# A change to a kernel

A Trainium2 kernel in raw Bass. Each change is traced through the code before it is run; then its result is given, and at the end why.

## The inputs

From the reference program:

~~~python
kernel_name = 'mk_macaron_d1_jaxref_r4_7f045b'
~~~

The reference program's inputs, by name, type and shape:

~~~text
L0_attn_hidden: float32 [8, 1024, 256]
L0_attn_Wk: float32 [64, 256]
L0_attn_Wv: float32 [64, 256]
L0_attn_Wq: float32 [64, 256]
L0_attn_Wo: float32 [256, 64]
L0_attn_ckw: float32 [64, 4]
L0_attn_ckb: float32 [64]
L0_attn_cvw: float32 [64, 4]
L0_attn_cvb: float32 [64]
L0_attn_cqw: float32 [64, 4]
L0_attn_cqb: float32 [64]
L0_attn_mW1: float32 [64, 64]
L0_attn_mW2: float32 [64, 64]
L0_attn_aW: float32 [64, 256]
L0_attn_ab: float32 [64]
L0_attn_eW: float32 [64, 256]
L0_attn_eb: float32 [64]
L0_attn_tW: float32 [64, 256]
L0_attn_tb: float32 [64]
L0_attn_norm_g: float32 [256]
L0_attn_gW: float32 [256, 256]
L0_attn_gb: float32 [256]
L0_ffn_gate_w: float32 [256, 8]
L0_ffn_w1: float32 [8, 256, 1024]
L0_ffn_w2: float32 [8, 1024, 256]
~~~

## The kernel

This version passes the check below. Parts that the changes do not touch are left out, as marked.

~~~python
from contextlib import ExitStack
import concourse.bass as bass
from concourse import mybir
F32 = mybir.dt.float32
F32R = mybir.dt.float32r
BF16 = mybir.dt.bfloat16
I32 = mybir.dt.int32
ALU = mybir.AluOpType
ACT = mybir.ActivationFunctionType
AX = mybir.AxisListType
P = 128
B, S, H = 8, 1024, 256
D = 64
CH = 128
NCH = S // CH
TOK = B * S
NT = TOK // P
KH = H // P
E, F, CAP = 8, 1024, 320
SLOTS = E * CAP
ST = SLOTS // P
PAIRS = E // 2
PT = ST // PAIRS
TURNS = (PT + 1) // 2
KF = F // P
# ... lines 26 to 29 left out
BW = B * CH
class Semaphores(dict):
    def __init__(self, nc, ctx, prefix):
        self.nc, self.ctx, self.prefix = nc, ctx, prefix
# ... lines 34 to 36 left out
def bc(ap, shape):
    return ap.broadcast_to(shape)
class Router:
    def __init__(self, nc, sems, ctx, ps, t, name, tiles, blocks):
        def sb(n, shape, dt=F32):
            return ctx.enter_context(nc.sbuf_tensor(f"{name}_{n}", shape, dt))
        self.nc, self.t, self.tiles, self.blocks = nc, t, tiles, blocks
        n = tiles
        self.mask, self.totals, self.running = (sb(k, [P, E, n + 1]) for k in ("mask", "totals", "running"))
        self.hit, self.onehot = sb("hit", [P, n, E]), sb("onehot", [P, n, E], BF16)
        self.place = sb("place", [P, E, n])
        self.top, self.rank, self.pos, self.over, self.slot = (
            sb(k, [P, n]) for k in ("top", "rank", "pos", "over", "slot"))
        self.slot_i, self.row_i, self.col_i = (sb(k, [P, n], I32) for k in ("slot_i", "row_i", "col_i"))
        self.row, self.col = sb("row", [P, n], BF16), sb("col", [P, n], BF16)
        self.row_hot = sb("row_hot", [P, n // 2, P, 2], BF16)
        self.col_hot = sb("col_hot", [P, n // 2, 3, ST, 2], BF16)
        self.found, self.empty = sb("found", [P, 3, ST]), sb("empty", [P, ST])
        self.token = sb("token", [P, ST])
        self.table = ps[:, 2, 0:3 * ST]
        self.counts = [(ps[:, 1, 0:E * n], ps[:, 3, 0:E * n])] if blocks == 1 else [
            (ps[:, b, 0:E * n], ps[:, b, E * n:2 * E * n]) for b in (3, 0)]
        self.chain, self.onehot_ready, self.counts_ready = sems["dve_done"], sems["onehot_ready"], sems["counts_ready"]
        self.col_hot_ready, self.row_hot_ready, self.table_ready = (
# ... lines 61 to 75 stand in the diff
        v.tensor_reduce(top[:], lg, AX.X, ALU.max).then_inc(chain, 1)
        dve.wait_ge(chain, c + 1)
        v.tensor_tensor(hit[:], lg, bc(top[:].unsqueeze(2), [P, n, E]), ALU.is_equal).then_inc(chain, 1)
        dve.wait_ge(chain, c + 2)
        v.tensor_tensor(hit[:], hit[:], bc(t["rank_of_expert"][:].unsqueeze(1), [P, n, E]), ALU.mult).then_inc(chain, 1)
        dve.wait_ge(chain, c + 3)
        v.tensor_reduce(rank[:], hit[:], AX.X, ALU.max).then_inc(chain, 1)
        dve.wait_ge(chain, c + 4)
# ... lines 84 to 89 stand in the diff
        v.tensor_tensor_scan(self.running[:].rearrange("p e n -> p (e n)"), self.mask[:].rearrange("p e n -> p (e n)"),
                             self.totals[:].rearrange("p e n -> p (e n)"), 0.0, ALU.mult, ALU.add).then_inc(chain, 1)
# ... lines 92 to 112 left out
    def hots(self, dve, q):
        v, t, n = self.nc.vector, self.t, self.tiles
        hot, rows, pairs, shape = self.col_hot, self.row_hot, n // 2, [P, n // 2, ST, 2]
        two = t["iota_two"][:].rearrange("p (r i) -> p r i", i=2)
# ... lines 117 to 132 left out
        v, t, chain, c = self.nc.vector, self.t, self.chain, self.START + self.LINKS * self.blocks
# ... lines 134 to 160 left out
def route(nc, sems, ctx, ps, t, name, weights):
    router = Router(nc, sems, ctx, ps, t, name, NT, 1)
    with nc.Block() as block:
        @block.sync
        def _(sp):
            for u in Weights.UNITS:
                weights.load(sp, 0, u)
        @block.scalar
        def _(act):
            weights.first_high(act)
        @block.gpsimd
        def _(pool):
            pool.wait_ge(router.index_ready, 1)
# ... lines 174 to 183 stand in the diff
            router.tabulate(pe, 0)
class Weights:
    UNITS = ("up", 0), ("up", 1), ("down", 0), ("down", 1)
    def __init__(self, nc, ctx, sems, t, name, rows_dram, passes_before):
        def sb(n, unit, dt):
# ... lines 189 to 197 stand in the diff
        self.high_done = {u: sems[f"high_done_{u[0]}{u[1]}"] for u in self.UNITS}
        self.low_done = {u: sems[f"low_done_{u[0]}{u[1]}"] for u in self.UNITS}
    def load(self, sp, g, u):
        dram = self.t["w1" if u[0] == "up" else "w2"]
        sp.dma_start(self.raw[u][:], dram[bass.ds(g * 2 + u[1], 1), :, :].rearrange("o (k p) n -> p (o k) n", p=P)
                     ).then_inc(self.loaded[u], 16)
    def gather(self, g):
        for i in range(PT):
            j = g * PT + i
            self.nc.gpsimd.indirect_dma_start(self.rows[:, j, :], None, self.rows_dram,
                                              bass.IndirectOffsetOnAxis(self.t["gather_index"][:, j:j + 1], 0),
                                              bounds_check=TOK - 1, oob_is_err=False).then_inc(self.gathered[i], 16)
    def first_high(self, act):
        for u in self.UNITS:
            act.wait_ge(self.loaded[u], 16)
# ... lines 213 to 218 stand in the diff
    def sem(n):
        return sems[n]
    def sb(n, shape, dt=F32):
        return ctx.enter_context(nc.sbuf_tensor(f"{name}_{n}", shape, dt))
    UP, DOWN = Weights.UNITS[0:2], Weights.UNITS[2:4]
    rows, gathered, before = weights.rows, weights.gathered, weights.passes_before * PAIRS
# ... lines 225 to 239 left out
    TILES = range(0, 2), range(2, 3), range(3, PT)
    FIRST = TILES[1].stop
# ... lines 242 to 263 left out
    scattered = sem("pool_dma_scattered")
    YS = [[(0, 0, P, 0), (1, 0, P, P), (2, 0, D, 2 * P)], [(2, D, D, 0), (3, 0, P, P), (4, 0, P, 2 * P)]]
    NY = len(YS[0])
    with nc.Block() as block:
        @block.sync
        def _(sp):
            for s in spent.values() if spent else ():
# ... lines 271 to 282 stand in the diff
                pool.wait_ge(var_done, nth + 1)
                nc.gpsimd.tensor_tensor(rstd[:, n], var_eps[:, n], t["minus_half"][:, n], ALU.pow).then_inc(rstd_done, 1)
            def power(g):
                power_of(g + 1, slice(0, PT))
            def scatter(g):
                for i in range(PT):
                    j = g * PT + i
                    pool.wait_ge(y_read, 2 * NY * g + (i + 1 if i < 2 else i + 2))
                    nc.gpsimd.indirect_dma_start(result_dram,
                                                 bass.IndirectOffsetOnAxis(t["scatter_index"][:, j:j + 1], 0),
                                                 rows[:, j, :], None,
                                                 bounds_check=TOK - 1, oob_is_err=False).then_inc(scattered, 16)
            power_of(0, slice(0, FIRST))
# ... lines 296 to 321 stand in the diff
                    v.bn_aggr(moments[:, i, :], stats[:, i, :]).then_inc(moments_done, 1)
                dve.wait_ge(moments_done, PT * g + tiles.stop)
                n = slice(tiles.start, tiles.stop)
                v.tensor_scalar(var_eps[:, n], moments[:, n, 1], LN_EPS, None, ALU.add).then_inc(var_done, 1)
# ... lines 326 to 336 left out
            def split_turned(g, i):
                dve.wait_ge(turned_copied, TURNS * g + i + 1)
                n = slice(TILES[i].start * P, TILES[i].stop * P)
                v.tensor_tensor(normedT_low[:, :, n], normedT[:, :, n], normedT_high[:, :, n].bitcast(F32),
                                ALU.subtract).then_inc(turned_split, 1)
            def shifted_logits(g):
                dve.wait_ge(logits_done, g + 1)
                v.tensor_copy(lg[:], ps[:, 5, 0:PT * E].rearrange("p (i e) -> p i e", e=E)).then_inc(lg_copied, 1)
# ... lines 345 to 347 left out
                v.tensor_tensor(lg[:], lg[:], bc(lmax[:].unsqueeze(2), [P, PT, E]),
                                ALU.subtract).then_inc(lg_shifted, 1)
            def probability(g, first):
# ... lines 351 to 355 left out
                v.reciprocal(prob[:], den[:]).then_inc(inv_done, 1)
                dve.wait_ge(inv_done, g + 1)
# ... lines 358 to 367 stand in the diff
                                       hidden_high[i][:, f, i * D:].bitcast(F32), ALU.max,
                                       ALU.subtract).then_inc(relu_split, 1)
            def finish(g, i, j):
                tile, p0, n, _ = YS[i][j]
                dve.wait_ge(y_done[i], NY * g + j + 1)
                r = rows[p0:p0 + n, bass.ds(g * PT + tile, 1), :].rearrange("p o h -> p (o h)")
# ... lines 374 to 386 stand in the diff
            def pair(g, first, last):
                for f in range(KF):
# ... lines 389 to 409 stand in the diff
                        low_piece(g + 1, UP[1], f)
# ... lines 411 to 415 left out
                for f in range(KF // 2):
                    low_piece(g + 1, DOWN[0], f)
                for j in range(NY):
                    finish(g, 1, j)
                    split_turned(g + 1, j)
# ... lines 421 to 442 stand in the diff
            pair(PAIRS - 1, False, True)
        @block.scalar
        def _(act):
            s = nc.scalar
            def high_piece(g, u, f):
                if f == 0:
                    act.wait_ge(weights.loaded[u], 16 * g + 16)
                if u[0] == "up":
                    act.wait_ge(up_done[u[1]], KF * (g - 1) + f + 1)
                elif f == 0:
                    act.wait_ge(y_done[u[1]], NY * g)
                s.copy(weights.piece(weights.high, u, f), weights.piece(weights.raw, u, f)
                       ).then_inc(weights.high_done[u], 1)
            def turned_tiles(g, i, first):
                if i == 0 and not first:
                    act.wait_ge(up_done[1], KF * g)
                act.wait_ge(turned, TURNS * g + i + 1)
                n = slice(TILES[i].start * P, TILES[i].stop * P)
                src = ps[:, i % 2, 0:KH * (n.stop - n.start)].rearrange("p (k c) -> p k c", k=KH)
                s.copy(normedT[:, :, n], src)
                s.copy(normedT_high[:, :, n], src).then_inc(turned_copied, 1)
# ... lines 464 to 466 left out
            def relu(g, i, f, first):
                if f == 0 and not first:
                    act.wait_ge(y_done[i], NY * g)
                act.wait_ge(up_done[i], KF * g + f + 1)
                s.activation(hidden_high[i][:, f, i * D:], ps[:, 2 + (KF * i + f) % 3, 0:CAP],
                             ACT.Relu).then_inc(relu_done, 1)
            def pair(g, first, last):
                for f in range(KF):
# ... lines 475 to 477 left out
                    if not first:
                        high_piece(g, DOWN[1], f)
                for f in range(KF):
                    relu(g, 1, f, first)
                    if f == 2:
# ... lines 483 to 488 stand in the diff
                    for f in range(KF):
                        high_piece(g + 1, DOWN[0], f)
                    for i in range(TURNS):
# ... lines 492 to 499 stand in the diff
            pair(PAIRS - 1, False, True)
        @block.tensor
        def _(pe):
# ... lines 503 to 516 left out
            def turn(g, i, first):
                tiles = TILES[i]
# ... lines 519 to 527 left out
            def up(g, i, first):
# ... lines 529 to 541 left out
            def down(g, i, j, first):
# ... lines 543 to 549 left out
                _, p0, n, c0 = YS[i][j]
# ... lines 551 to 572 left out
def first_route(nc, sems, moe, ctx, ps, t, xT_dram, weights, x_copy, x_copied):
    def sem(n):
        return sems[n]
    def sb(n, shape, dt=F32):
        return ctx.enter_context(nc.sbuf_tensor(f"first_{n}", shape, dt))
    GROUP, BLOCK, FLIGHT, WIDE = 8, 32, 4, 32
    GROUPS, BLOCKS, PER = NT // GROUP, NT // BLOCK, BLOCK // GROUP
    router = Router(nc, moe, ctx, ps, t, "first", BLOCK, BLOCKS)
    xt = [sb(f"xt{i}", [P, KH, GROUP * P]) for i in range(FLIGHT)]
    along = [sb(f"along{i}", [P, 2, P]) for i in range(2)]
    stage, mean, gate_wide = sb("stage", [P, 4, P]), sb("mean", [P, E]), sb("gate_wide", [P, KH, WIDE])
    def logits_of(q):
        return ps[:, 4 + 2 * q:6 + 2 * q, :].rearrange("p a (n c) -> p (a n) c", c=WIDE)[:, :, 0:E]
    gate_loaded, consts = sem("gate_loaded"), sem("consts")
    loaded = [sem(f"loaded{i}") for i in range(FLIGHT)]
    mean_done, prepared = sem("mean_done"), sem("prepared")
    made, copied, placed = sem("made"), sem("copied"), sem("placed")
    loads = [(t["ident"][:], t["d_ident"]), (stage[:, 0, :], t["d_upper"]), (stage[:, 1, :], t["d_ones"]),
             (stage[:, 2, :], t["d_iota"]), (t["rank_of_expert"][:], t["d_rank"]), (t["partition"][:], t["d_partition"])]
    with nc.Block() as block:
        @block.sync
        def _(sp):
            sp.dma_start(t["gate_w"][:], t["d_gate_w"].rearrange("(k p) e -> p k e", p=P)).then_inc(gate_loaded, 16)
            sp.dma_start(stage[:, 3, :], t["d_mean_w"]).then_inc(gate_loaded, 16)
            for i in range(GROUPS):
                if i >= FLIGHT:
                    sp.wait_ge(made, i - FLIGHT + 1)
                sp.dma_start(xt[i % FLIGHT][:], xT_dram[:, i * GROUP * P:(i + 1) * GROUP * P].rearrange("(k p) n -> p k n", p=P)
                             ).then_inc(loaded[i % FLIGHT], 16)
            for u in Weights.UNITS:
                weights.load(sp, 0, u)
            sp.dma_start(x_copy[0][0], x_copy[1][0]).then_inc(x_copied, 16)
        @block.scalar
        def _(act):
            for dst, src in loads:
                act.dma_start(dst, src).then_inc(consts, 16)
            for i in range(GROUPS):
                act.wait_ge(made, i + 1)
                if i >= 2:
                    act.wait_ge(placed, i - 1)
                nc.scalar.copy(along[i % 2][:].rearrange("p h c -> p (h c)"), ps[:, i % 2, 0:2 * P]).then_inc(copied, 1)
            weights.first_high(act)
        @block.gpsimd
        def _(pool):
            pool.wait_ge(router.index_ready, 1)
            weights.gather(0)
        @block.vector
        def _(dve):
            v = nc.vector
            v.memset(gate_wide[:], 0.0).then_inc(prepared, 1)
            v.memset(t["minus_half"][:], -0.5).then_inc(prepared, 1)
            dve.wait_ge(mean_done, 1)
            v.tensor_copy(mean[:], ps[:, 3, 0:E]).then_inc(prepared, 1)
            dve.wait_ge(prepared, 3)
            v.tensor_tensor(gate_wide[:, :, 0:E], t["gate_w"][:], bc(mean[:].unsqueeze(1), [P, KH, E]),
# ... lines 628 to 634 stand in the diff
            v.tensor_copy(t["iota_bf"][:], stage[:, 2, :]).then_inc(prepared, 1)
            v.tensor_copy(t["iota_two"][:].rearrange("p (r i) -> p r i", i=2),
                          bc(stage[:, 2, :].unsqueeze(2), [P, P, 2])).then_inc(prepared, 1)
            dve.wait_ge(prepared, 9)
            for q in range(BLOCKS):
                dve.wait_ge(placed, PER * (q + 1))
# ... lines 641 to 646 stand in the diff
            def products(i):
                pe.wait_ge(loaded[i % FLIGHT], 16 * (i // FLIGHT) + 16)
                if i >= 2:
                    pe.wait_ge(copied, i - 1)
                x = xt[i % FLIGHT][:].rearrange("p k (h j c) -> p k h j c", h=2, c=P)
                for k in range(KH):
                    for j in range(4):
                        last = mm(ps[j * WIDE:(j + 1) * WIDE, i % 2, 0:2 * P].rearrange("p (h c) -> p h c", h=2),
                                  gate_wide[:, k, :], x[:, k, :, j, :], start=(k == 0), stop=(k == KH - 1))
                last.then_inc(made, 1)
            def place(i):
                pe.wait_ge(copied, i + 1)
                for h in range(2):
                    at = i % 2 * 2 + h
                    last = nc.tensor.transpose(ps[:, 4 + i // 2, at * P:(at + 1) * P], along[i % 2][:, h, :], t["ident"][:])
                last.then_inc(placed, 1)
            pe.wait_ge(gate_loaded, 32)
            for k in range(KH):
                last = mm(ps[:, 3, 0:E], stage[:, 3, :], t["gate_w"][:, k, :], start=(k == 0), stop=(k == KH - 1))
            last.then_inc(mean_done, 1)
            pe.wait_ge(prepared, 4)
            products(0)
            pe.wait_ge(consts, 16 * len(loads))
            place(0)
            for i in range(1, GROUPS):
                products(i)
                place(i)
                if i == PER:
                    router.count(pe, 0)
            router.tabulate(pe, 0)
# ... lines 677 to 707 stand in the diff
        return ctx.enter_context(nc.sbuf_tensor(f"att_{n}", shape, dt))
    def two(n, shape):
# ... lines 710 to 722 stand in the diff
    raw_kv, raw_q = sb("raw_kv", [P, B, TAPS - 1 + CH]), sb("raw_q", [P, B, TAPS - 1 + CH])
    keep, eta = sb("keep", [P, B, CH]), sb("eta", [P, B, CH])
    mom = sb("mom", [P, B, CH])
# ... lines 726 to 730 left out
    zeros = sb("zeros", [P, CH])
    Q, QAB = sb("Q", [P, B, CH]), sb("QAB", [P, B, CH])
    KV = two("KV", [P, B, CH])
# ... lines 734 to 742 stand in the diff
    squares = sb("squares", [P, 3, B, D])
# ... lines 744 to 747 left out
    hid2, hid2_ab = (sb(n, [P, B, CH]) for n in ("hid2", "hid2_ab"))
    sig_h2 = P2 = hid2
# ... lines 750 to 756 stand in the diff
    var_done, n_clipped, powered = sem("var_done"), sem("n_clipped"), sem("powered")
# ... lines 758 to 782 left out
    x_v = x_dram.rearrange("(b c t) h -> c t b h", b=B, t=CH)
# ... lines 784 to 790 stand in the diff
    paired = DD[:, 0, :].rearrange("p (s n) -> p s n", n=CH)
    def pair_of(s):
        return [(slice(q * D, (q + 1) * D), s // 2 * HALF + 2 * q + s % 2) for q in range(2)]
    with nc.Block() as block:
        @block.sync
        def _(sp):
            def load_res(c):
# ... lines 798 to 806 stand in the diff
                sp.wait_ge(x2_stored, 16 * c + 16)
                sp.wait_ge(x2_turned, 2 * c + 2)
                load_res(c + 1)
            sp.wait_ge(x2_ready, 2 * NCH - 1)
            sp.wait_ge(x2_late, 1)
            store(NCH - 1)
            sp.wait_ge(x2_stored, 16 * NCH)
        @block.gpsimd
        def _(pool):
            g = nc.gpsimd
            def prep(c, very_first):
# ... lines 818 to 822 left out
                g.tensor_tensor(MIX[:, :, 0:D], bc(fold[:].unsqueeze(1), [P, B, D]),
                                bc(AB[:, :, CH - 1:CH], [P, B, D]), ALU.mult).then_inc(mix_ready, 1)
                g.tensor_tensor(MIX[:, :, D:P], bc(fold_low[:].unsqueeze(1), [P, B, D]),
                                bc(carry[:, :, CH - 1:CH], [P, B, D]), ALU.mult).then_inc(mix_ready, 1)
            def hidden(c, par, first):
# ... lines 828 to 831 left out
                g.tensor_tensor(hid_m[:], bc(hid[:].unsqueeze(2), [P, B, 2, D]),
                                bc(ENDS[par][:].unsqueeze(3), [P, B, 2, D]), ALU.mult).then_inc(hid_m_ready, 1)
# ... lines 834 to 842 stand in the diff
                g.tensor_tensor(rstd[:, n], var_eps[:, n], t["minus_half"][:, n], ALU.pow).then_inc(rstd_done, 1)
# ... lines 844 to 857 left out
            def residual(c, par, h):
# ... lines 859 to 862 left out
                g.tensor_tensor(x_res[:, n, :], x_res[:, n, :], GATE[par][:, n, :], ALU.add).then_inc(x2_ready, 1)
# ... lines 864 to 890 left out
        @block.vector
# ... lines 892 to 906 stand in the diff
                dve.wait_ge(stats_done, B * c + batches.stop)
# ... lines 908 to 914 left out
            def stats_of(c):
                dve.wait_ge(x_loaded, 16 * c + 16)
                dve.wait_ge(x_normed, B * c)
                moments_of(c, range(B))
            def first_stats():
                dve.wait_ge(x_loaded, 16)
                moments_of(0, range(0, HALF))
                dve.wait_ge(x_loaded_late, 16)
# ... lines 923 to 936 left out
            def tap(c, lane, n):
                y, x, w, done = lane
# ... lines 939 to 996 left out
            def gates(c, par, pairs, first):
                if not first:
                    dve.wait_ge(x2_ready, 2 * c - 2)
                for i in pairs:
                    dve.wait_ge(gate_made, 4 * c + i + 1)
                    src = A if i % 2 else BB
# ... lines 1003 to 1075 left out
            def gated_output(c, par, h, src=DD):
                dve.wait_ge(o_rs_ready, 2 * c + h + 1)
                src = src.rearrange("p a (b n) -> p (a b) n", n=H)
# ... lines 1079 to 1158 left out
            step(NCH - 1, 1, False, True, norm_too=False)
            logits(NCH - 1)
# ... lines 1161 to 1171 stand in the diff
                for h, src in enumerate((A, BB)):
                    act.wait_ge(x_turned, 2 * c + h + 1)
                    if h and load:
                        act.dma_start(x_norm[:], step_of(x_v, c + 1)).then_inc(x_loaded, 16)
                    s.copy(xT_high[:, :, h * HW:(h + 1) * HW], src).then_inc(x_turned_copied, 1)
# ... lines 1177 to 1187 left out
            def kv_projection(c):
                act.wait_ge(halo_kv, c + 1)
                act.wait_ge(kv_made, c + 1)
                s.copy(raw_kv[:, :, TAPS - 1:], wide(A)).then_inc(kv_copied, 1)
# ... lines 1192 to 1289 left out
            def step(c, par, first, last, load=True, final=False):
# ... lines 1291 to 1320 left out
                if not last:
                    keys(c + 1, False, final)
# ... lines 1323 to 1329 stand in the diff
            turned(0, True)
            kv_projection(0)
# ... lines 1332 to 1349 left out
        def _(pe):
# ... lines 1351 to 1391 left out
            def gates(c, pairs, logits_too):
                for i in pairs:
                    dst = A if i % 2 else BB
# ... lines 1395 to 1472 left out
            def new_state(c, par):
# ... lines 1474 to 1477 left out
                for b in range(B):
                    dst = wide(C)[:, b, :]
# ... lines 1480 to 1489 left out
            def gram(n):
                pe.wait_ge(consts, 16 * len(loads))
                pe.wait_ge(w2_copied, n + 1)
                for b in range(B):
                    w2 = read_w[D:P, b, D:P]
# ... lines 1495 to 1610 left out
def build(nc, d):
    with ExitStack() as sems, ExitStack() as first_sems, ExitStack() as whole:
        def keep(n, shape, dt=F32):
            return whole.enter_context(nc.sbuf_tensor(n, shape, dt))
        ps = whole.enter_context(nc.psum_tensor("ps", [P, 8, 512], F32))
        t = {
            "ident": keep("ident", [P, P]), "partition": keep("partition", [P, 1]),
            "rank_of_expert": keep("rank_of_expert", [P, E]), "gate_w": keep("gate_w", [P, KH, E]),
            "gate_c": keep("gate_c", [P, KH, E]),
            "upper": keep("upper", [P, P], BF16), "iota_bf": keep("iota_bf", [P, P], BF16),
# ... lines 1621 to 1627 stand in the diff
        x1 = nc.dram_tensor("x1", (TOK, H), F32, kind="Internal").ap()
        first = Semaphores(nc, first_sems, "first_")
# ... lines 1630 to 1636 stand in the diff
            with ExitStack() as ctx:
                first_route(nc, first, moe, ctx, ps[:], t, d["xT"], weights, x_copy, x_copied)
            with ExitStack() as ctx:
                experts(nc, moe, ctx, ps[:], t, "moe1", weights, x1, (x_copy[0][1], x_copy[1][1]), x_copied,
# ... lines 1641 to 1653 stand in the diff
                route(nc, moe, ctx, ps[:], t, "route2", weights)
            with ExitStack() as ctx:
                experts(nc, moe, ctx, ps[:], t, "moe2", weights, d["out"])
def kernel(**inputs):
# ... lines 1658 to 1666 left out
    low = np.arange(P) >= D
# ... lines 1668 to 1696 left out
~~~

## The check

Each version is built for the chip and then run in the instruction-level simulator with its race detector on. The run must end, and the outputs must be finite and agree with the reference within bounds. A version can fail by a data race, a semaphore race, a deadlock, NaN or inf, wrong values, a read of memory that it has not written, or a refusal by the build. The simulator fills memory that was never written with NaN and refuses most reads of bytes that still belong to an earlier tile. The race detector takes semaphore waits and drains, with what follows from them, as order. Queue order serves between TensorE's matmuls and transposes, except in the row-tile case below; on another engine it does not order a compute instruction's write after an earlier compute instruction's read, whatever the distance. It also counts as data races, when nothing orders them, two engines on one PSUM bank and 32-partition quadrant, reads included; two matmuls from different row tiles of one tiling mode into one bank and quadrant; and two Pool instructions in which different Q7 cores both read or both write the same 16 partitions, the cores being counted from each operand's start partition. A wait on an engine's compute instruction covers its earlier compute instructions. Most reads of SBUF or PSUM bytes last written under another tensor's name are refused, padding included.

## Change 1, to the kernel above

~~~diff
--- before.py
+++ after.py
@@ -61,15 +61,16 @@
             sems["col_hot_ready"], sems["row_hot_ready"], sems["table_ready"])
         self.index_ready = sems["index_ready"]
     START, LINKS = 2, 18
-    def start(self, dve):
+    def start(self, dve, c):
         v = self.nc.vector
         v.memset(self.mask[:], 1.0).then_inc(self.chain, 1)
-        dve.wait_ge(self.chain, 1)
+        dve.wait_ge(self.chain, c + 1)
         v.memset(self.mask[:, :, 0:1], 0.0)
         v.memset(self.totals[:, :, 0:1], 0.0).then_inc(self.chain, 1)
-        dve.wait_ge(self.chain, 2)
+        dve.wait_ge(self.chain, c + 2)
     def slots(self, dve, q, lg):
-        v, t, n, c, chain = self.nc.vector, self.t, self.tiles, self.START + self.LINKS * q, self.chain
+        v, t, n, chain = self.nc.vector, self.t, self.tiles, self.chain
+        c = self.START * (q > 0) + self.LINKS * q
         top, hit, rank, onehot, place, pos, over, slot = (
             self.top, self.hit, self.rank, self.onehot, self.place, self.pos, self.over, self.slot)
         cum, tot = self.counts[q]
@@ -84,6 +85,9 @@
         v.tensor_tensor(onehot[:], hit[:], bc(rank[:].unsqueeze(2), [P, n, E]),
                         ALU.is_equal).then_inc(self.onehot_ready, 1)
         v.tensor_scalar(slot[:], rank[:], -float(CAP), float(E * CAP) - 1.0, ALU.mult, ALU.add).then_inc(chain, 1)
+        if q == 0:
+            self.start(dve, 5)
+            c = self.START
         dve.wait_ge(self.counts_ready, q + 1)
         v.tensor_copy(self.totals[:, :, 1:], tot.rearrange("p (e n) -> p e n", e=E)).then_inc(chain, 1)
         dve.wait_ge(chain, c + 6)
@@ -174,10 +178,10 @@
             weights.gather(0)
         @block.vector
         def _(dve):
-            router.start(dve)
             router.slots(dve, 0, t["logits"][:])
             router.hots(dve, 0)
             router.indices(dve)
+            weights.first_low(dve)
         @block.tensor
         def _(pe):
             router.count(pe, 0)
@@ -189,9 +193,9 @@
             shape = [P, KH, F] if unit[0] == "up" else [P, KF, H]
             return ctx.enter_context(nc.sbuf_tensor(f"{name}_{n}_{unit[0]}{unit[1]}", shape, dt))
         self.nc, self.t, self.rows_dram, self.passes_before = nc, t, rows_dram, passes_before
-        self.rows = ctx.enter_context(nc.sbuf_tensor(f"{name}_rows", [P, ST, H], F32))
+        self.rows = t["rows"]
         self.gathered = [sems[f"pool_dma_gathered_{i}"] for i in range(PT)]
-        self.raw = {u: sb("raw", u, F32) for u in self.UNITS}
+        self.raw = t["raw"]
         self.high = {u: sb("high", u, F32R) for u in self.UNITS}
         self.low = {u: sb("low", u, F32R) for u in self.UNITS}
         self.loaded = {u: sems[f"loaded_{u[0]}{u[1]}"] for u in self.UNITS}
@@ -213,6 +217,15 @@
             for f in range(KF):
                 self.nc.scalar.copy(self.piece(self.high, u, f), self.piece(self.raw, u, f)
                                     ).then_inc(self.high_done[u], 1)
+    def low_piece(self, dve, g, u, f):
+        dve.wait_ge(self.high_done[u], KF * g + f + 1)
+        self.nc.vector.tensor_tensor(self.piece(self.low, u, f), self.piece(self.raw, u, f),
+                                     self.piece(self.high, u, f).bitcast(F32),
+                                     ALU.subtract).then_inc(self.low_done[u], 1)
+    def first_low(self, dve):
+        for u in self.UNITS[0:3]:
+            for f in range(KF):
+                self.low_piece(dve, 0, u, f)
     def piece(self, w, u, f):
         return w[u][:, :, f * P:(f + 1) * P] if u[0] == "up" else w[u][:, f:f + 1, :]
 def experts(nc, sems, ctx, ps, t, name, weights, result_dram, x_copy=None, copied=None, later=None, spent=None):
@@ -271,12 +284,23 @@
                 sp.sem_clear(s)
             for i in range(PT):
                 sp.wait_ge(gathered[i], 16 * (before + 1))
-            for dst, src in later.loads if later else ():
-                sp.dma_start(dst, src).then_inc(later.loaded, 16)
-            with sp.Fori(1, PAIRS) as g:
-                for u in Weights.UNITS:
+            def units(g, some):
+                for u in some:
                     sp.wait_ge(weights.low_done[u], g * KF)
                     weights.load(sp, g, u)
+            units(1, UP)
+            if x_copy is not None:
+                sp.dma_start(*x_copy).then_inc(copied, 16)
+            units(1, DOWN)
+            with sp.Fori(2, PAIRS) as g:
+                units(g, Weights.UNITS)
+            if later:
+                for u in UP:
+                    sp.wait_ge(weights.low_done[u], PAIRS * KF)
+                for dst, src in later.loads:
+                    sp.dma_start(dst, src).then_inc(later.loaded, 16)
+                sp.wait_ge(scattered, 16 * ST)
+                later.load_first(sp)
         @block.gpsimd
         def _(pool):
             def power_of(nth, n):
@@ -296,26 +320,32 @@
             power_of(1, slice(FIRST, PT))
             nc.gpsimd.memset(hidden_high[1][:, :, 0:D].bitcast(F32), 0.0).then_inc(padded, 1)
             nc.gpsimd.memset(hidden_low[1][:, :, 0:D].bitcast(F32), 0.0).then_inc(padded, 1)
-            for g in range(1, PAIRS):
-                weights.gather(g)
+            def gathered_rows(g):
                 for i in range(PT):
                     pool.wait_ge(gathered[i], 16 * (before + g + 1))
+            weights.gather(1)
+            gathered_rows(1)
+            weights.gather(2)
+            power(1)
+            gathered_rows(2)
+            weights.gather(3)
+            if copied is not None:
+                pool.wait_ge(copied, 32)
             for g in range(PAIRS):
-                if g + 1 < PAIRS:
+                if 0 < g < PAIRS - 1:
                     power(g + 1)
-                if g == 0 and copied is not None:
-                    pool.wait_ge(copied, 32)
                 scatter(g)
+                if later and g == PAIRS - 2:
+                    later.round_low(pool)
             pool.wait_ge(scattered, 16 * (weights.passes_before + 1) * ST)
         @block.vector
         def _(dve):
             v = nc.vector
-            def norm_tiles(g, tiles, between=lambda i: None):
+            def norm_tiles(g, tiles):
                 for i in tiles:
                     dve.wait_ge(gathered[i], 16 * (before + g + 1))
                     v.bn_stats(stats[:, i, :], rows[:, bass.ds(g * PT + i, 1), :].rearrange("p o h -> p (o h)")
                                ).then_inc(stats_done, 1)
-                    between(i)
                 dve.wait_ge(stats_done, PT * g + tiles.stop)
                 v.memset(spare[:], 0.0)
                 for i in tiles:
@@ -358,10 +388,7 @@
                 v.tensor_scalar(prob[:], prob[:], 0.5, None, ALU.mult).then_inc(prob_ready, 1)
                 dve.wait_ge(prob_ready, g + 1)
             def low_piece(g, u, f):
-                dve.wait_ge(weights.high_done[u], KF * g + f + 1)
-                v.tensor_tensor(weights.piece(weights.low, u, f), weights.piece(weights.raw, u, f),
-                                weights.piece(weights.high, u, f).bitcast(F32),
-                                ALU.subtract).then_inc(weights.low_done[u], 1)
+                weights.low_piece(dve, g, u, f)
             def low_hidden(g, i, f):
                 dve.wait_ge(relu_done, 2 * KF * g + KF * i + f + 1)
                 v.scalar_tensor_tensor(hidden_low[i][:, f, i * D:], ps[:, 2 + (KF * i + f) % 3, 0:CAP], 0.0,
@@ -374,13 +401,8 @@
                 v.scalar_tensor_tensor(r, ps[p0:p0 + n, 6 + (NY * i + j) % 2, 0:H],
                                        prob[p0:p0 + n, tile:tile + 1], r, ALU.mult,
                                        ALU.add).then_inc(y_read, 1)
-            def low_pieces(g, u, first, last):
-                for f in range(first, last):
-                    low_piece(g, u, f)
-            def beside_up(g, i, f, first, last):
-                if first:
-                    low_piece(g, DOWN[i], f)
-                elif i == 0:
+            def beside_up(g, i, f, last):
+                if i == 0:
                     low_piece(g, DOWN[1], f)
                 elif not last:
                     low_piece(g + 1, UP[0], f)
@@ -389,21 +411,21 @@
                     if first and f == 2:
                         split_turned(0, 2)
                     low_hidden(g, 0, f)
-                    beside_up(g, 0, f, first, last)
+                    beside_up(g, 0, f, last)
                 for f in range(KF):
                     low_hidden(g, 1, f)
                     if f == 0:
                         shifted_logits(g)
                     elif f == 3:
                         probability(g, first)
-                    beside_up(g, 1, f, first, last)
+                    beside_up(g, 1, f, last)
+                if last and later:
+                    later.fold(dve)
                 if not last:
                     norm(g + 1)
                 finish(g, 0, 0)
                 if not last:
                     normalise(g + 1)
-                if first:
-                    low_pieces(g + 1, UP[0], 0, KF)
                 finish(g, 0, 1)
                 if not last:
                     for f in range(KF):
@@ -421,22 +443,12 @@
                     if j == 0:
                         for f in range(KF // 2, KF):
                             low_piece(g + 1, DOWN[0], f)
-            def between_stats(i):
-                if i == 0:
-                    low_piece(0, UP[0], 7)
-                    low_piece(0, UP[1], 0)
-                elif i == 1:
-                    low_piece(0, UP[1], 1)
-            low_pieces(0, UP[0], 0, 7)
-            norm_tiles(0, range(0, FIRST), between_stats)
-            low_pieces(0, UP[1], 2, 4)
+            norm_tiles(0, range(0, FIRST))
             normalise_tiles(0, range(0, FIRST), 0)
             norm_tiles(0, range(FIRST, PT))
             split_turned(0, 0)
-            low_piece(0, UP[1], 4)
             split_turned(0, 1)
             normalise_tiles(0, range(FIRST, PT), 1)
-            low_pieces(0, UP[1], 5, KF)
             pair(0, True, False)
             with dve.Fori(1, PAIRS - 1) as g:
                 pair(g, False, False)
@@ -483,6 +495,8 @@
                         exponentials(g)
                     if not last:
                         high_piece(g + 1, UP[0], f)
+                if last and later:
+                    later.round_high(act)
                 if not last:
                     for f in range(KF):
                         high_piece(g + 1, UP[1], f)
@@ -492,8 +506,6 @@
                         turned_tiles(g + 1, i, False)
             turned_tiles(0, 0, True)
             turned_tiles(0, 1, True)
-            if x_copy is not None:
-                act.dma_start(*x_copy).then_inc(copied, 16)
             pair(0, True, False)
             with act.Fori(1, PAIRS - 1) as g:
                 pair(g, False, False)
@@ -628,7 +640,6 @@
                             ALU.subtract).then_inc(prepared, 1)
             v.tensor_tensor(t["gate_c"][:], t["gate_w"][:], bc(mean[:].unsqueeze(1), [P, KH, E]),
                             ALU.subtract).then_inc(prepared, 1)
-            router.start(dve)
             dve.wait_ge(consts, 16 * len(loads))
             v.tensor_copy(t["upper"][:], stage[:, 0, :]).then_inc(prepared, 1)
             v.tensor_copy(t["ones_bf"][:], stage[:, 1, :]).then_inc(prepared, 1)
@@ -641,6 +652,7 @@
                 router.slots(dve, q, logits_of(q))
                 router.hots(dve, q)
             router.indices(dve)
+            weights.first_low(dve)
         @block.tensor
         def _(pe):
             mm = nc.tensor.matmul
@@ -677,31 +689,60 @@
             router.count(pe, 1)
             router.tabulate(pe, 1)
 class AttentionInputs:
-    def __init__(self, nc, ctx, sems, d):
+    def __init__(self, nc, ctx, sems, t, d):
         def sb(n, shape):
             return ctx.enter_context(nc.sbuf_tensor(f"att_{n}", shape, F32))
+        stage, start, gate, x2T = (t["raw"][u][:].rearrange("p k n -> p (k n)") for u in Weights.UNITS)
+        cols = KH * (3 * P + H + D)
         self.conv_kv, self.conv_q = sb("conv_kv", [P, TAPS + 1]), sb("conv_q", [P, TAPS + 1])
-        self.b_ae, self.b_t, self.b_g, self.norm_g = (
-            sb("b_ae", [P, 1]), sb("b_t", [P, D]), sb("b_g", [P, H]), sb("norm_g", [P, H]))
-        self.fold, self.fold_low = sb("fold", [P, D]), sb("fold_low", [P, D])
-        self.ab_start = sb("ab_start", [P, 1])
-        self.state, self.read_w = sb("state0", [P, B, 3 * D]), sb("read_w", [P, B, P])
-        self.gate = sb("GATE1", [P, B, H])
-        stage, cols = self.gate[:].rearrange("p b n -> p (b n)"), KH * (3 * P + H + D)
+        self.b_ae, self.b_t, self.ab_start = sb("b_ae", [P, 1]), sb("b_t", [P, D]), sb("ab_start", [P, 1])
+        self.one_fold, self.fold_low = sb("fold", [P, D]), sb("fold_low", [P, D])
+        self.read_w = sb("read_w", [P, B, P])
+        self.w_high, self.w_low, self.w_o_high, self.w_o_low, self.mean_a, self.mean_e = (
+            ctx.enter_context(nc.sbuf_tensor(f"att_{n}", shape, F32R)) for n, shape in (
+                ("w_high", [P, KH, 3 * P + H + D]), ("w_low", [P, KH, 3 * P + H + D]), ("w_o_high", [P, H]),
+                ("w_o_low", [P, H]), ("mean_a", [P, P]), ("mean_e", [P, P])))
         self.w = stage[:, 0:cols].rearrange("p (k n) -> p k n", k=KH)
         self.w_o = stage[:, cols:cols + H]
         self.means = [stage[:, cols + H + i * P:cols + H + (i + 1) * P] for i in range(2)]
+        self.gates = [a.rearrange("p (b n) -> p b n", b=B) for a in (gate, stage)]
+        self.x2T = x2T.rearrange("p (k n) -> p k n", k=KH)
+        self.state = start[:, 0:3 * D * B].rearrange("p (b n) -> p b n", b=B)
+        self.b_g, self.norm_g = (start[:, 3 * D * B + i * H:3 * D * B + (i + 1) * H] for i in range(2))
+        self.x_norm, self.x_res = (t["rows"][:, i * B:(i + 1) * B, :] for i in range(2))
+        self.nc, self.x1 = nc, d["x1"]
+        self.folded, self.rounded = sems["folded"], sems["rounded"]
+        self.x_loaded, self.x_loaded_late = sems["x_loaded"], sems["x_loaded_late"]
         self.loaded = sems["consts"]
         self.loads = [
             (self.w, d["w_x"].rearrange("(k p) n -> p k n", p=P)), (self.w_o[0:D, :], d["w_o"]), (self.w_o[D:P, :], d["w_o"]),
             (self.conv_kv[:], d["conv_kv"]), (self.conv_q[:], d["conv_q"]),
-            (self.b_ae[:], d["b_ae"]), (self.b_t[:], d["b_t"]), (self.b_g[:], d["b_g"]), (self.norm_g[:], d["norm_g"]),
-            (self.means[0], d["mean_a"]), (self.means[1], d["mean_e"]), (self.fold[:], d["fold"]),
+            (self.b_ae[:], d["b_ae"]), (self.b_t[:], d["b_t"]), (self.b_g, d["b_g"]), (self.norm_g, d["norm_g"]),
+            (self.means[0], d["mean_a"]), (self.means[1], d["mean_e"]), (self.one_fold[:], d["fold"]),
             (self.fold_low[:], d["fold_low"]), (self.state[0:D, :, 0:D], d["w1T"]),
             (self.state[0:D, :, D:2 * D], d["w1T"]), (self.state[0:D, :, 2 * D:3 * D], d["w2T"]),
             (self.read_w[0:D, :, 0:D], d["w2T"]), (self.read_w[D:P, :, 0:D], d["minus_i"]),
             (self.ab_start[:], d["ab_start"])]
-def memory_attention(nc, sems, ctx, ps, t, x_dram, out_dram, given):
+    def fold(self, dve):
+        v = self.nc.vector
+        dve.wait_ge(self.loaded, 16 * len(self.loads))
+        w_gate = self.w[:, :, 3 * P:3 * P + H]
+        v.tensor_tensor(w_gate, w_gate, bc(self.norm_g.unsqueeze(1), [P, KH, H]), ALU.mult).then_inc(self.folded, 1)
+        v.tensor_tensor(self.b_g, self.b_g, self.norm_g, ALU.mult).then_inc(self.folded, 1)
+    def round_high(self, act):
+        act.wait_ge(self.folded, 2)
+        for high, whole in ((self.w_high, self.w), (self.w_o_high, self.w_o), (self.mean_a, self.means[0]),
+                            (self.mean_e, self.means[1])):
+            self.nc.scalar.copy(high[:], whole).then_inc(self.rounded, 1)
+    def round_low(self, pool):
+        pool.wait_ge(self.rounded, 4)
+        for high, low, whole in ((self.w_high, self.w_low, self.w), (self.w_o_high, self.w_o_low, self.w_o)):
+            self.nc.gpsimd.tensor_tensor(low[:], whole, high[:].bitcast(F32), ALU.subtract).then_inc(self.rounded, 1)
+    def load_first(self, sp):
+        x = self.x1.rearrange("(b c t) h -> c t b h", b=B, t=CH)[0:1, :, :, :].rearrange("o t b h -> t (o b) h")
+        for n, done in ((slice(0, B // 2), self.x_loaded), (slice(B // 2, B), self.x_loaded_late)):
+            sp.dma_start(self.x_norm[:, n, :], x[:, n, :]).then_inc(done, 16)
+def memory_attention(nc, sems, moe, ctx, ps, t, x_dram, out_dram, given):
     def sem(n):
         return sems[n]
     def sb(n, shape, dt=F32):
@@ -710,13 +751,11 @@
         return [sb(f"{n}{i}", shape) for i in range(2)]
     HALF = B // 2
     HW = HALF * CH
-    w_high, w_low = sb("w_high", [P, KH, 3 * P + H + D], F32R), sb("w_low", [P, KH, 3 * P + H + D], F32R)
+    w_high, w_low, w_o_high, w_o_low = given.w_high, given.w_low, given.w_o_high, given.w_o_low
+    mean_a, mean_e, x_norm, x_res = given.mean_a, given.mean_e, given.x_norm, given.x_res
     KV_COLS, QQ_COLS, AE_COLS, GT_COLS = slice(0, P), slice(P, 2 * P), slice(2 * P, 3 * P), slice(3 * P, 3 * P + H + D)
-    w_o_high, w_o_low = sb("w_o_high", [P, H], F32R), sb("w_o_low", [P, H], F32R)
     conv_kv, conv_q, b_ae, b_t = given.conv_kv, given.conv_q, given.b_ae, given.b_t
-    b_g, norm_g, fold, fold_low, ab_start = given.b_g, given.norm_g, given.fold, given.fold_low, given.ab_start
-    mean_a, mean_e = sb("mean_a", [P, P], F32R), sb("mean_e", [P, P], F32R)
-    x_norm = sb("x_norm", [P, B, H])
+    b_g, norm_g, fold, fold_low, ab_start = given.b_g, given.norm_g, given.one_fold, given.fold_low, given.ab_start
     stats, moments, var_eps, rstd = sb("stats", [P, B, 6]), sb("moments", [P, B, 2]), sb("var_eps", [P, B]), sb("rstd", [P, B])
     minus_mean, shift = sb("minus_mean", [P, B]), sb("shift", [P, B])
     xT_high, xT_low = sb("xT_high", [P, KH, BW], F32R), sb("xT_low", [P, KH, BW], F32R)
@@ -734,9 +773,8 @@
     P1, M, AB = sb("P1", [P, B, CH]), sb("M", [P, B, CH]), sb("AB", [P, B, CH])
     spare = sb("spare", [P, 1])
     KM, MIX = sb("KM", [P, B, 2, D]), sb("MIX", [P, B, P])
-    GATE, ENDS = [sb("GATE0", [P, B, H]), given.gate], two("ENDS", [P, B, 2])
+    GATE, ENDS = given.gates, two("ENDS", [P, B, 2])
     THETA, KNORM = two("THETA", [P, B]), two("KNORM", [P, B])
-    x_res = sb("x_res", [P, B, H])
     state, read_w = [given.state, sb("state1", [P, B, 3 * D])], given.read_w
     sig_h, hid, slope = sb("sig_h", [P, B, D]), sb("hid", [P, B, D]), sb("slope", [P, B, D])
     hid_m = sb("hid_m", [P, B, 2, D])
@@ -750,7 +788,7 @@
     retrieved_high, retrieved_low = sb("retrieved_high", [P, HALF, CH], F32R), sb("retrieved_low", [P, HALF, CH], F32R)
     o_sq = squares[:].rearrange("p a b n -> p (a b n)")[:, 0:HALF * H].rearrange("p (b n) -> p b n", n=H)
     o_sum, o_mean, o_rs = sb("o_sum", [P, B]), sb("o_mean", [P, B]), sb("o_rs", [P, B])
-    x2T = sb("x2T", [P, KH, BW])
+    x2T = given.x2T
     consts, folded, rounded = sem("consts"), sem("folded"), sem("rounded")
     x_loaded, x_loaded_late = sem("x_loaded"), sem("x_loaded_late")
     stats_done, moments_done, rstd_done, x_normed = sem("stats_done"), sem("moments_done"), sem("rstd_done"), sem("x_normed")
@@ -784,7 +822,7 @@
     out_v = out_dram.rearrange("(b c t) h -> c t b h", b=B, t=CH)
     def step_of(a, c):
         return a[bass.ds(c, 1), :, :, :].rearrange("o t b h -> t (o b) h")
-    w_whole, w_o_whole, mean_whole, loads = given.w, given.w_o, given.means, given.loads
+    loads = given.loads
     A, BB, C, DD = (ps[:, 2 * i:2 * i + 2, :] for i in range(4))
     def wide(pair):
         return pair.rearrange("p a (b n) -> p (a b) n", n=CH)
@@ -798,9 +836,10 @@
                 sp.dma_start(x_res[:], step_of(x_v, c)).then_inc(res_loaded, 16)
             def store(c):
                 sp.dma_start(step_of(out_v, c), x_res[:]).then_inc(x2_stored, 16)
-            sp.dma_start(x_norm[:, 0:HALF, :], step_of(x_v, 0)[:, 0:HALF, :]).then_inc(x_loaded, 16)
-            sp.dma_start(x_norm[:, HALF:B, :], step_of(x_v, 0)[:, HALF:B, :]).then_inc(x_loaded_late, 16)
             load_res(0)
+            for n, s in moe.items():
+                if not n.startswith("pool_dma"):
+                    sp.sem_clear(s)
             with sp.Fori(0, NCH - 1) as c:
                 sp.wait_ge(x2_ready, 2 * c + 2)
                 store(c)
@@ -834,9 +873,7 @@
             def setup():
                 g.memset(carry[0:D, :, :], 0.0).then_inc(folded, 1)
                 g.memset(state[0][D:P, :, :], 0.0).then_inc(folded, 1)
-                pool.wait_ge(rounded, 4)
-                for high, low, whole in ((w_high, w_low, w_whole), (w_o_high, w_o_low, w_o_whole)):
-                    g.tensor_tensor(low[:], whole, high[:].bitcast(F32), ALU.subtract).then_inc(rounded, 1)
+                pool.wait_ge(folded, 5)
             def first_norm(h):
                 n = slice(h * HALF, (h + 1) * HALF)
                 pool.wait_ge(var_done, h + 1)
@@ -892,15 +929,10 @@
         def _(dve):
             v = nc.vector
             def start():
-                dve.wait_ge(consts, 16 * len(loads))
                 v.memset(zeros[:], 0.0).then_inc(folded, 1)
                 v.memset(spare[:], 0.0).then_inc(lg_read, 1)
                 v.memset(raw_kv[:, :, 0:TAPS - 1], 0.0).then_inc(halo_kv, 1)
                 v.memset(raw_q[:, :, 0:TAPS - 1], 0.0).then_inc(halo_q, 1)
-                w_gate = w_whole[:, :, GT_COLS.start:GT_COLS.start + H]
-                v.tensor_tensor(w_gate, w_gate, bc(norm_g[:].unsqueeze(1), [P, KH, H]),
-                                ALU.mult).then_inc(folded, 1)
-                v.tensor_tensor(b_g[:], b_g[:], norm_g[:], ALU.mult).then_inc(folded, 1)
             def moments_of(c, batches):
                 for b in batches:
                     v.bn_stats(stats[:, b, :], x_norm[:, b, :]).then_inc(stats_done, 1)
@@ -1161,11 +1193,6 @@
         @block.scalar
         def _(act):
             s = nc.scalar
-            def setup():
-                act.wait_ge(folded, 5)
-                for high, whole in ((w_high[:], w_whole), (w_o_high[:], w_o_whole), (mean_a[:], mean_whole[0]),
-                                    (mean_e[:], mean_whole[1])):
-                    s.copy(high, whole).then_inc(rounded, 1)
             def turned(c, first, load=True):
                 if not first:
                     act.wait_ge(gate_made, 4 * c)
@@ -1323,7 +1350,6 @@
                     hidden(c + 1, False)
                 if last:
                     output_norms(c, first, 1, A)
-            setup()
             new_turned(0)
             new_gram(0)
             first_normalise()
@@ -1621,7 +1647,9 @@
             "iota_two": keep("iota_two", [P, 2 * P], BF16), "ones_bf": keep("ones_bf", [P, P], BF16),
             "minus_half": keep("minus_half", [P, B]), "logits": keep("logits", [P, NT, E]),
             "gather_index": keep("gather_index", [P, ST], I32), "scatter_index": keep("scatter_index", [P, ST], I32),
-            "w1": d["w1"], "w2": d["w2"],
+            "w1": d["w1"], "w2": d["w2"], "rows": keep("weights_rows", [P, ST, H]),
+            "raw": {u: keep(f"weights_raw_{u[0]}{u[1]}", [P, KH, F] if u[0] == "up" else [P, KF, H])
+                    for u in Weights.UNITS},
         }
         for n in ("ident", "iota", "partition", "rank", "gate_w", "upper", "mean_w", "ones"):
             t["d_" + n] = d[n]
@@ -1630,7 +1658,7 @@
         x_copied = sems.enter_context(nc.semaphore("x_copied"))
         moe = Semaphores(nc, sems, "moe_")
         att = Semaphores(nc, sems, "att_")
-        given = AttentionInputs(nc, whole, att, d)
+        given = AttentionInputs(nc, whole, att, t, {**d, "x1": x1})
         x_copy = [a.rearrange("(s a b) h -> s a (b h)", s=2, b=4) for a in (x1, d["x"])]
         with ExitStack() as outer:
             weights = Weights(nc, outer, moe, t, "weights1", d["x"], 0)
@@ -1641,13 +1669,7 @@
                         given, first)
         first_sems.close()
         with ExitStack() as ctx:
-            memory_attention(nc, att, ctx, ps[:], t, x1, d["out"], given)
-        with nc.Block() as block:
-            @block.sync
-            def _(sp):
-                for n, s in moe.items():
-                    if not n.startswith("pool_dma"):
-                        sp.sem_clear(s)
+            memory_attention(nc, att, moe, ctx, ps[:], t, x1, d["out"], given)
         with ExitStack() as outer:
             weights = Weights(nc, outer, moe, t, "weights2", d["out"], 1)
             with ExitStack() as ctx:
~~~

### Trace

1. Hunks in order.
- `Router.start` takes a base `c` and now runs inside `slots` at `q == 0`.
- `route` and `first_route` drop `start` and add `weights.first_low(dve)`.
- `rows` and `raw` become kernel-long tensors in `t`.
- `low_piece`/`first_low` move into `Weights`.
- The sync engine in `experts` unrolls trip 1, issues `x_copy`, then loads attention inputs and the first `x_norm`.
- The Pool gathers are unrolled, and `round_low` is added.
- DVE loses `between`, `low_pieces` and the `first` cases, and gains `fold`. ACT gains `round_high` and loses `x_copy`.
- `AttentionInputs` takes views of `raw` and `rows`.
- Attention drops its weight preparation and clears the `moe` semaphores.

2. Does the chain count still close? At `q = 0`, `c = 0`. Top, two hits and rank take `chain` to 4 and slot to 5. `start(dve, 5)` goes to 6, waits 6, goes to 7, waits 7. Then `c = 2`, the totals copy gives 8, and the wait is `c + 6 = 8`. At `q = 1`, `c = 20`, as before. `mask` and `totals` are first used after `start`. Exact.

3. `first_low` waits `high_done[u] >= f + 1`. ACT's `first_high` supplies eight for every unit after `loaded >= 16`, so UP0, UP1 and DOWN0 reach `low_done` 8 in the route block. In pair 0, `beside_up(0, 0, f)` does DOWN1 of group 0, and `beside_up(0, 1, f)` does UP0 of group 1. ACT supplies that by `high_piece(g + 1, UP[0], f)` after `relu(0, 1, f)`, needing `loaded[UP0] >= 32`. The sync engine loads it after `low_done >= 8`, already met. No cycle. Piece `f` of `low[UP0]` is overwritten only after ACT's wait on `up_done[0] >= f + 1`, seen through `high_done`.

4. Trips on sync: `units(1, UP)` waits 8; `x_copy` takes `copied` to 32 with the half from `first_route`; `units(1, DOWN)` waits 8, with DOWN1's eight coming in pair 0. At `g = 3` the waits are 24, met in pair 2. UP totals are 8 + 3·8 = 32 = `PAIRS * KF`, reached in pair 2. `low_done >= 32` means every DVE read of that raw unit is finished, and each followed ACT's read through `high_done`. The loads into up0 and up1 therefore overwrite free bytes.

5. Does the preparation deadlock? The chain is loads, `fold` (DVE, pair 3 after both loops), `round_high` (ACT, after its relu loop), `round_low` (Pool, after `scatter(2)`), `scatter(3)`, then sync's `scattered >= 320`. DVE's loops need relus that ACT issues before `round_high`. `finish` in pair 3 needs PE only as printed. `round_low` waits `rounded >= 4`, and ACT waited `folded >= 2`, so DVE's writes are ordered by transitivity. It terminates.

6. View sizes: each raw unit holds 2048 floats.
- Stage: 2·704 + 256 + 2·128 = 1920.
- Start: 8·192 + 512 = 2048.
- The gates and `x2T` need 2048 each.
- `rows` has 20 tiles; 0–7 and 8–15 are used.

All fit. Every byte keeps one tensor name, so the foreign-name refusal does not arise. `self.fold` is now a method, and the tensor is `one_fold`, which attention reads.

7. `load_first` writes rows 0–7 and reads `x1` after `scattered >= 16 * ST`, the total of all twenty scatters. Those followed `copied >= 32` on Pool. The Trainium skill's DMA page says a full increment means landed data, and 320 can be met only by all twenty. `load_res(0)` runs in the next block, after Pool's same wait.

8. Pool power order: `power_of(0)`, `power_of(1)`, `power(1)` = `power_of(2)`, then `power(2)` at `g = 1` and `power(3)` at `g = 2`. The sequence is unchanged. `gathered[i]` has one DMA in flight each: `gather(1)` follows `var_done >= 2`, which follows all group-0 gathers; gathers 2 and 3 follow `gathered_rows(1)` and `(2)`. `norm(3)` on DVE waits for gather 3 itself.

9. What did the lost wait on gather 3 also order? In the second pass `rows_dram` and `result_dram` are both `d["out"]`. `gather(3)` may still be reading while `scatter(0)` writes; `scatter(0)` waits `y_read` of pair 0, which says nothing about gather 3. Being on the same queue is not a substitute for a completion wait, by the skill's DMA page. Do the rows overlap? Each slot holds its own token if the router gives one expert per token (`top` by max, `hit`, `rank`), so groups 3 and 0 address different rows. The scatters are unordered among themselves in one tensor too, so whole-tensor treatment would already matter there. Only an empty slot gathering a stand-in token could collide; 8192 tokens against 8·320 slots makes empties unlikely unless routing is skewed. The lines forming `gather_index` are left out. This stays a possible race, not a shown one.

10. The `sem_clear` over `moe` moves to the start of attention. The printed attention lines use only `att` semaphores, and the expert block ends before it; `route2` comes after the attention block. `spent` is cleared at a block start in the same manner. No clear meets a live wait in the printed lines.

11. Which orders went with the removed attention setup? `folded` is 2 from `fold`, plus two Pool memsets and DVE's `zeros`, again 5; Pool waits 5. `rounded` is already 6 on entry, so a PE wait on it no longer covers Pool's memset of `state[0][D:P]`. ACT's wait on `folded` is gone too. Does a reader lean on either? The heads of `new_state`, `new_turned` and the Pool call order are left out. A direct wait on `folded >= 5`, or one on Pool's `rstd` after `setup`, would cover it. Neither is visible.

12. Space: expert phases lose about 1.75 KiB (16 KiB of inputs out, 14.25 KiB of rounded weights in). Attention gains 4 KiB (52 against 48). The total cannot be formed from the printed lines.

13. DVE without the interleaved pieces: `bn_aggr` follows `stats_done`, the variance add follows `moments_done`, and `split_turned` follows `turned_copied`. No printed order depended on the removed pieces.

14. Weighing: counts, slot sharing and the cross-engine chain close. The riskiest printed access is the attention load over raw up0/up1, closed by `sp.wait_ge(weights.low_done[u], PAIRS * KF)`. Two race possibilities remain: gather 3 against scatter 0 in `d["out"]`, and the memset coverage in attention. No printed line carries either to a failure. The forecast is a pass, with a data race as the main alternative.

Verdict before the run: it passes the check (chance of passing: 60 in 100).

### Result

The version passed the check. It also gave the right result on a Trainium2 chip.

## Why change 1 passed

A near version failed with a data race:

~~~text
RaceCondition: Serialization hazard (Pool instruction with Q7 core 0 writing SBUF partitions 64-79 then Pool instruction with Q7 core 4 writing SBUF partitions 64-79): the earlier instruction is Pool instruction #56 and engine Pool is only synchronized with Pool instructions through #54 when the current instruction issues; two Q7 cores both reading, or both writing, the same 16 SBUF partitions at the same time can corrupt data and hang the Pool engine (seen on trn2 hardware). Make the Pool engine wait for the earlier instruction's completion before it issues the current one.
Earlier instruction:
[cut]
~~~

From that version to this one:

~~~diff
--- before.py
+++ after.py
@@ -874,4 +874,5 @@
                 g.memset(carry[0:D, :, :], 0.0).then_inc(folded, 1)
                 g.memset(state[0][D:P, :, :], 0.0).then_inc(folded, 1)
+                pool.wait_ge(folded, 5)
             def first_norm(h):
                 n = slice(h * HALF, (h + 1) * HALF)
~~~

The easiest place to break was attention's Pool `setup`. The change moved the low-weight subtractions to `round_low`, and with them went `pool.wait_ge(rounded, 4)`. In the kernel before the change, ACT waited `folded >= 5` before incrementing `rounded`, so that Pool wait also covered Pool's own two memsets.

The new version puts `pool.wait_ge(folded, 5)` directly after them. `folded` gets exactly five increments: two from `fold`, two from the Pool memsets and one from the `zeros` memset. The value 5 therefore cannot be met before both memsets have completed.

The near version lacks only that line. Its message says Pool instruction #56 wrote partitions 64-79 with core 0 and was not waited for before another wrote them with core 4. `g.memset(state[0][D:P, :, :], 0.0)` starts at partition 64, so core 0 serves 64-79; it is likely #56. In an operand starting at partition 0, core 4 serves 64-79. The later instruction is likely the first full-height Pool operation, such as the one in `first_norm`; the message does not name the pair.

The deciding rule comes from the message: Pool must wait for the earlier instruction's completion. The skill's GPSIMD page agrees that consecutive Pool instructions are no barrier between cores. The message says the hazard was seen on trn2 hardware; no chip run of the near version is shown.

The trace in hindsight. The forecast was right, but the trace never named the Q7-core hazard. Step 11 decided most: it counted `folded` as "again 5; Pool waits 5" and then turned to readers of the memset, without saying that this wait separates the start-64 memset from later start-0 Pool operations.

Step 12 is false: "14.25 KiB of rounded weights in" is 3584 floats, 14 KiB, so "lose about 1.75 KiB" is 2 KiB. Step 4's "At `g = 3` the waits are 24, met in pair 2" holds only for DOWN1: DVE makes group 2's low pieces of UP0, UP1 and DOWN0 in pair 1, so their waits are met there.

The pass settles, for the checker, step 9's doubt on gather 3 against scatter 0 and step 11's on memset coverage; neither was reported. Steps 9, 10 and 11 rested on left-out lines, and step 9's empty-slot remark on a guess.

To carry over. When a change moves work out of a Pool block and removes its wait, check whether that wait also separated Pool instructions whose operands start at different partitions, and count the replacement's increments to see that it needs the earlier instruction's own.
